# A change to a kernel

A Trainium2 kernel in raw Bass. Each change is traced through the code before it is run; then its result is given, and at the end why.

## The inputs

The reference program's inputs, by name, type and shape:

~~~text
x: float32 [64, 64, 256]
itok_B_0_15: int32 [64]
itok_B_6_14: int32 [64]
L0_cond_down_W: float32 [64, 256]
L0_cond_down_b: float32 [64]
L0_cond_up_W: float32 [256, 64]
L0_cond_up_b: float32 [256]
L0_cond_expert_W: float32 [16, 64, 64]
L0_cond_expert_b: float32 [16, 64]
L0_cond_domain_emb: float32 [16, 64]
L0_cond_ln_gamma: float32 [256]
L0_cond_ln_beta: float32 [256]
L1_cond_ln_g: float32 [256]
L1_cond_ln_b: float32 [256]
L1_cond_subj_emb: float32 [32, 64]
L1_cond_hyp_w1: float32 [64, 128]
L1_cond_hyp_b1: float32 [128]
L1_cond_hyp_w2: float32 [128, 128]
L1_cond_hyp_b2: float32 [128]
L1_cond_sty_w1: float32 [128, 64]
L1_cond_sty_b1: float32 [64]
L1_cond_sty_w2: float32 [64, 512]
L1_cond_sty_b2: float32 [512]
L1_cond_router_w: float32 [256, 8]
L1_cond_exp_w1: float32 [8, 256, 1024]
L1_cond_exp_b1: float32 [8, 1024]
L1_cond_exp_w2: float32 [8, 1024, 256]
L1_cond_exp_b2: float32 [8, 256]
~~~

## The kernel

This version passes the check below. Parts that the changes do not touch are left out, as marked.

~~~python
from contextlib import ExitStack
import concourse.bass as bass
from concourse import mybir
F32 = mybir.dt.float32
F16 = mybir.dt.float16
I32 = mybir.dt.int32
U32 = mybir.dt.uint32
ALU = mybir.AluOpType
ACT = mybir.ActivationFunctionType
AX = mybir.AxisListType.X
P = 128
ITEMS, T, D = 64, 64, 256
A, ADAPTERS = 64, 16
SUBJECTS, SE, SH = 32, 64, 128
EXPERTS, FF = 8, 1024
TOKENS = ITEMS * T
DC = D // P
FC = FF // P
GROUP = 512
# ... lines 20 to 22 left out
SUB = 2
SLOTS = SUB * P
WHOLE = 2 * TOKENS // SLOTS
HALF = EXPERTS - 1
TILES = WHOLE + HALF
QUEUE = TOKENS + SLOTS
IDLE = EXPERTS * QUEUE
NONE_ROW = ADAPTERS
CHUNK = 1024
CHUNKS = 2 * EXPERTS * DC * FF // CHUNK
# ... lines 33 to 38 left out
W2_AT = EXPERTS * DC * FF
# ... lines 40 to 48 left out
ROW_TOKEN, ROW_DIFF, ROW_FIRST, ROW = 2 * D, 2 * D + 2, 2 * D + 4, 2 * D + 8
LN_G, LN_B, HYP_B1, HYP_B2, STY_B2, B1 = 0, DC, 2 * DC, 2 * DC + 1, 2 * DC + 2, 4 * DC + 2
FEATURE_COLS = B1 + EXPERTS * FC
class At:
    def __init__(self, h, c=0):
        self.g = h * 2 + c
        self.par = c % 2
        self.half = h + c // 2
def wait(eng, sem, value):
    if not isinstance(value, int) or value > 0:
        eng.wait_ge(sem, value)
def wait_apart(eng, held, *waits):
    waits = [(sem, value if isinstance(value, int) else eng.to_reg(value)) for sem, value in waits]
    if not isinstance(waits[0][1], int):
        eng.wait_ge(held, 1)
    for sem, value in waits:
        wait(eng, sem, value)
# ... lines 66 to 71 left out
def build(nc, x, ids, subject_ids, down_w, down_b, up_w, up_b, adapter_w, adapter_b, domain_emb,
# ... lines 73 to 77 left out
    queues = nc.dram_tensor("queues", (IDLE + SLOTS, ROW // 2), U32, kind="Internal").ap()
    with ExitStack() as whole:
        def sem(name):
            return whole.enter_context(nc.semaphore(name))
        def keep(name, shape, dt):
            return whole.enter_context(nc.sbuf_tensor(name, shape, dt))
        w_high = keep("w_high", [P, CHUNKS * CHUNK], F16)
        w_low = keep("w_low", [P, CHUNKS * CHUNK], F16)
        feat = keep("feat", [P, FEATURE_COLS], F32)
        ident16 = keep("ident16", [P, P], F16)
        tile_expert = keep("tile_expert", [1, TILES], I32)
        tile_row = keep("tile_row", [1, TILES], I32)
        tile_expert_f = keep("tile_expert_f", [P, TILES], F32)
        banks = whole.enter_context(nc.psum_tensor("banks", [P, 8, 512], F32))
        program(nc, sem, locals())
def program(nc, sem, env):
    (x_rows, ids, subject_ids, down_w, down_b, up_w, up_b, adapter_w, adapter_b, domain_emb, gamma0,
     beta0, subj_emb, hyp_w1, hyp_w2, sty_w1, sty_b1, sty_w2, feature, router_w, expert_w, out_rows,
     spare_rows, queues) = (env[n] for n in (
         "x_rows", "ids", "subject_ids", "down_w", "down_b", "up_w", "up_b", "adapter_w",
         "adapter_b", "domain_emb", "gamma0", "beta0", "subj_emb", "hyp_w1", "hyp_w2", "sty_w1",
         "sty_b1", "sty_w2", "feature", "router_w", "expert_w", "out_rows", "spare_rows", "queues"))
    out, exp_b2 = env["out"], env["exp_b2"]
    w_high, w_low, feat, ident16, tile_expert, tile_row, tile_expert_f, banks = (
        env[n] for n in ("w_high", "w_low", "feat", "ident16", "tile_expert", "tile_row",
                         "tile_expert_f", "banks"))
    with ExitStack() as ctx:
# ... lines 105 to 110 left out
        row_no = sb("row_no", [P, ITEMS // 2], U32)
        expert_no = sb("expert_no", [P, EXPERTS])
        queue_start = sb("queue_start", [P, EXPERTS])
        earlier16 = sb("earlier16", [P, P], F16)
        ones16 = sb("ones16", [P, P], F16)
        dw = sb("dw", [P, DC, A])
        ab = sb("ab", [A, 2])
        uw = sb("uw", [A + 1, D])
        g0 = sb("g0", [P, D])
        b0 = sb("b0", [P, D])
# ... lines 121 to 124 left out
        h_rows = sb("h_rows", [P, 2, GT, ROW], F16)
        b2 = sb("b2", [P, EXPERTS * D])
        rT = sb("rT", [P, 2, 2 * DC * SLOTS], F16)
        stage = sb("stage", [P, STAGES, CHUNK])
        xb = sb("xb", [P, 2, GT, D])
        rb = sb("rb", [P, 2, GT, D])
        nb = sb("nb", [P, GT, D])
        xT = sb("xT", [P, DC, GROUP])
        hT = sb("hT", [P, DC, GROUP])
# ... lines 134 to 148 left out
        pad_row = sb("pad_row", [P, ROW], F16)
        tile_no = sb("tile_no", [P, TILES])
# ... lines 151 to 155 left out
        top_at = sb("top_at", [P, GT, 8], U32)
        choice = sb("choice", [P, GT, 2])
        mask = sb("mask", [P, GT, 2, EXPERTS])
        chosen = sb("chosen", [P, GT, EXPERTS], F16)
        chosen_sum = sb("chosen_sum", [P, GT, EXPERTS], F16)
        place = sb("place", [P, GT, EXPERTS])
        slot_f = sb("slot_f", [P, GT, 2])
        slot = sb("slot", [P, 2, GT, 2], U32)
        fields = sb("fields", [P, 2, SUB, ROW - ROW_TOKEN], F16)
        token = sb("token", [P, 2, SUB], U32)
        gate = sb("gate", [P, 2, SUB])
        ratio = sb("ratio", [P, SUB])
        norm = sb("norm", [P, SUB])
        share = sb("share", [P, SUB])
        wrows = w_low[:, ROWS_AT * CHUNK:CHUNKS * CHUNK].bitcast(F32)
        wsel = w_low[0:A, ADAPTERS_AT * CHUNK:ROWS_AT * CHUNK].bitcast(F32)
        table_rows = adapter_w.rearrange("n (o a) -> (n o) a", a=A)
        scratch = w_high[:, 24 * CHUNK:32 * CHUNK].bitcast(F32)
        at = [0]
        def scr(rows, cols):
            at[0] += cols
            return scratch[0:rows, at[0] - cols:at[0]]
# ... lines 178 to 190 left out
        sw2 = scr(SH // 2, 2 * D)
# ... lines 192 to 201 left out
        zero_out = hT[:, 0, 0:D]
        earlier = hT[:, 1, 0:P]
        first_tokens = hT[:, 1, P:P + 2 * GT].rearrange("p (a t) -> p a t", t=GT)
        spare_no = hT[:, 1, P + 2 * GT:P + 2 * GT + 1]
        MOST = max(EARLY, WHOLE - EARLY)
        G = MOST * EXPERTS
# ... lines 208 to 210 left out
        def per_expert(k, n=1):
            at = G + 2 * MOST + k * EXPERTS
            return tabs[:, at:at + n * EXPERTS]
# ... lines 214 to 217 left out
        def normed(i):
            return xT if i.g == GROUPS - 1 else hT
        def float_field(rows, at):
            return rows[:, :, at:at + 2].bitcast(F32).rearrange("p t o -> p (t o)")
        def token_field(rows, flat):
            field = rows[:, :, ROW_TOKEN:ROW_TOKEN + 2] if len(rows.shape) == 3 else rows[:, :, :, ROW_TOKEN:ROW_TOKEN + 2]
            return field.bitcast(I32).rearrange(flat)
        ps_x = banks[:, 0:2, :]
        def ps_n(i):
            return banks[:, 4:6, :] if i.g == GROUPS - 1 else ps_x
        ps_u = banks[:, 2:4, :].rearrange("p a b -> p (a b)").rearrange("p (t d) -> p t d", d=D)
        ps_h = banks[:, 4:6, :].rearrange("p a b -> p (a b)").rearrange("p (t d) -> p t d", d=D)
        ps_down = banks[0:A, 6, :]
        def ps_lg(i):
            return banks[:, 6 if i.g < FIRST else 4, 0:GT * EXPERTS].rearrange("p (t e) -> p t e", e=EXPERTS)
        ps_dom = banks[0:A, 7, :]
        def ps_rank(i):
            return banks[:, 7 if i.g < FIRST else 4, 0:GT * EXPERTS].rearrange("p (t e) -> p t e", e=EXPERTS)
        def ps_style(c):
            return banks[:, 5, (4 + c) * ITEMS:(5 + c) * ITEMS]
        def ps_count(k):
            return banks[:, 6 if k == 0 else 5, 0:EXPERTS]
        ids_loaded, down_loaded = sem("ids_loaded"), sem("down_loaded")
        early_loaded, late_loaded = sem("early_loaded"), sem("late_loaded")
        pool_consts, cleared_zero = sem("pool_consts"), sem("cleared_zero")
        rows_cleared, rows_numbered, filled = sem("rows_cleared"), sem("rows_numbered"), sem("filled")
        hot_ready, part_ready, rows_known = sem("hot_ready"), sem("part_ready"), sem("rows_known")
        rows_loaded = [sem(f"rows_loaded{g}") for g in range(GROUPS)]
        rows_turned, adapters_copied = sem("rows_turned"), sem("adapters_copied")
        net_done, net_ready, style_step, lnz_ready = (
            sem("net_done"), sem("net_ready"), sem("style_step"), sem("lnz_ready"))
        dom_row, spare_stored = sem("dom_row"), sem("spare_stored")
        x_loaded = [sem("x_loaded0"), sem("x_loaded1")]
        x1_stored = [sem("x1_stored0"), sem("x1_stored1")]
        stage_loaded = [sem(f"stage_loaded{s}") for s in range(STAGES)]
        (xT_done, xT_ready, down_done, act_ready, adapt_done, dom_ready, up_done, st0_ready,
         mv0_ready, ve0_ready, rs0_ready, centred_ready, x1_ready, st1_ready, mv1_ready, ve1_ready,
         rs1_ready, shift1_ready, n_ready, nT_done, hT_ready) = (sem(n) for n in (
             "xT_done", "xT_ready", "down_done", "act_ready", "adapt_done", "dom_ready", "up_done",
             "st0_ready", "mv0_ready", "ve0_ready", "rs0_ready", "centred_ready",
             "x1_ready", "st1_ready", "mv1_ready", "ve1_ready", "rs1_ready", "shift1_ready",
             "n_ready", "nT_done", "hT_ready"))
        (stT_ready, varT_ready, rsT_ready, scaled_ready, h_ready, h_rest_ready, logits_done,
         logits_copied, back_done, high_ready, low_ready) = (sem(n) for n in (
             "stT_ready", "varT_ready", "rsT_ready", "scaled_ready",
             "h_ready", "h_rest_ready", "logits_done", "logits_copied", "back_done", "high_ready", "low_ready"))
        aff_ready = [sem("aff_ready0"), sem("aff_ready1")]
        w_high_ready, w_low_ready = sem("w_high_ready"), sem("w_low_ready")
        (top_ready, top_at_ready, choice_ready, mask_ready, chosen_ready, rank_done, sum_ready,
         place_ready, picked_ready, slot_f_ready, slots_known) = (sem(n) for n in (
             "top_ready", "top_at_ready", "choice_ready", "mask_ready", "chosen_ready", "rank_done",
             "sum_ready", "place_ready", "picked_ready", "slot_f_ready", "slots_known"))
        scattered = [sem("scattered0"), sem("scattered1")]
        counted, counts_known, table_step = sem("counted"), sem("counts_known"), sem("table_step")
        early_known, late_known = sem("early_known"), sem("late_known")
        N_DOWN, N_EARLY, N_LATE = 2, 6, 8
        N_POOL = 13
        def iterations(body):
            for i in range(GROUPS):
                body(At(i // 2, i % 2))
        def back(i, n):
            g = i.g - n
            return At(g // 2, g % 2) if 0 <= g < GROUPS else None
        def chunks(i):
            start = sum(CUTS[:i.g])
            return [(q, q % STAGES, q // STAGES) for q in range(start, start + CUTS[i.g])]
        def fill_queue(eng, e):
            count = eng.value_load(counts[0:1, bass.ds(e, 1)], min_val=0, max_val=TOKENS)
            eng.dma_start(queues[bass.ds(e * QUEUE + count, SLOTS)].rearrange("(s p) d -> p s d", p=P),
                          bcast(pad_row[:].bitcast(U32), 1, [P, SUB, ROW // 2])).then_inc(filled, 16)
        hid = xb[:].rearrange("p a t d -> p (a t d)").rearrange("p (c s) -> p c s", s=SLOTS)
        split_room = stage[:].rearrange("p a n -> p (a n)").bitcast(F16).rearrange("p (v a c s) -> p v a c s", v=2, a=2, s=SLOTS)
        hid_high, hid_low = split_room[:, 0], split_room[:, 1]
# ... lines 291 to 299 stand in the diff
            sem(n) for n in ("in_done", "hid_ready", "split_high", "split_low",
                             "out_done", "y_ready"))
        ratio_ready, meta_taken, gate_step, gate_ready, gated, added = (
            sem(n) for n in ("ratio_ready", "meta_taken", "gate_step", "gate_ready", "gated", "added"))
        PAIRS = FC // 2
        class Tile(At):
            def __init__(self, h, c=0, sub=SUB):
                At.__init__(self, h, c)
                self.sub = sub
                self.rows = sub * P
                self.subs = self.g * SUB if sub == SUB else self.g + WHOLE * (SUB - 1)
        def half_tile(h, c=0):
            return Tile(h, c, 1)
# ... lines 313 to 318 stand in the diff
        def field(i, place, dt):
            at = place - ROW_TOKEN
            return fields[:, i.par, 0:i.sub, at:at + 2].bitcast(dt).rearrange("p s o -> p (s o)")
        def expert_of(eng, i):
            return eng.value_load(tile_expert[0:1, bass.ds(i.g, 1)], min_val=0, max_val=EXPERTS - 1)
        def tile(g):
            return Tile(g // 2, g % 2)
        LAST = GROUPS - 1
        last_group = At(LAST // 2, LAST % 2)
        group_before = At(FIRST // 2, FIRST % 2)
        last_early = At(COUNTED // 2, COUNTED % 2)
        last_chunks = At(GROUPS // 2, GROUPS % 2)
        with nc.Block() as block:
            @block.sync
            def _(sp):
                def of(rows, g):
                    return rows[g] if isinstance(g, int) else rows[bass.ds(g, 1)].rearrange("o p t d -> (o p) t d")
                def load_x(i):
                    sp.dma_start(xb[:, i.par], of(x_rows, i.g)).then_inc(x_loaded[i.par], 16)
                def store_x1(i):
                    sp.wait_ge(x1_ready, i.g + 1)
                    sp.dma_start(of(out_rows, i.g), rb[:, i.par]).then_inc(x1_stored[i.par], 16)
                def load_weights(i, some=slice(None)):
                    for q, slot, turn in chunks(i)[some]:
                        wait(sp, w_low_ready, q - STAGES + 1)
                        sp.dma_start(stage[:, slot], expert_w[q]).then_inc(stage_loaded[slot], 16)
                load_x(At(0, 0))
                for dst, src in ((dw[:], down_w), (ab[:, 0:1], down_b)):
                    sp.dma_start(dst, src).then_inc(down_loaded, 16)
                for dst, src in ((uw[0:A], up_w), (uw[A:A + 1], up_b)):
                    sp.dma_start(dst, src).then_inc(early_loaded, 16)
                load_weights(At(0, 0), slice(0, 2))
                for dst, src in ((g0[:], spread(gamma0, P)), (b0[:], spread(beta0, P)), (hw1, hyp_w1), (feat[:], feature),
                                 (hw2, hyp_w2), (sw1, sty_w1), (sw2, sty_w2), (rw[:], router_w)):
                    sp.dma_start(dst, src).then_inc(late_loaded, 16)
                sp.wait_ge(rows_loaded[0], GATHERS * 16)
                load_x(At(0, 1))
                load_weights(At(0, 0), slice(2, STAGES))
                def body(i):
                    if i.g == 1:
                        sp.wait_ge(cleared_zero, 1)
                        sp.dma_start(spare_rows, zero_out).then_inc(spare_stored, 16)
                        sp.wait_ge(rows_numbered, 2)
                        sp.dma_start(queues[IDLE:IDLE + SLOTS].rearrange("(s p) d -> p s d", p=P),
                                     bcast(pad_row[:].bitcast(U32), 1, [P, SUB, ROW // 2])).then_inc(filled, 16)
                    if i.g == 0:
                        return
                    s2 = back(i, 1)
                    if i.g == 1:
                        load_weights(i, slice(0, 2))
                    if i.g + 1 < GROUPS:
                        sp.wait_ge(up_done, s2.g + 1)
                        load_x(At(s2.half + 1, s2.par))
                    load_weights(i, slice(2 if i.g == 1 else 0, None))
                    store_x1(s2)
                    if i.g == 5:
                        sp.dma_start(b2[:], spread(exp_b2, P)).then_inc(b2_loaded, 16)
                iterations(body)
                load_weights(last_chunks)
                def load(i):
                    row = sp.value_load(tile_row[0:1, bass.ds(i.g, 1)], min_val=0, max_val=IDLE)
                    wait(sp, in_done, (i.g - 1) * PAIRS)
# ... lines 381 to 391 stand in the diff
                sp.wait_ge(early_known, 1)
                for par in range(2):
                    sp.wait_ge(scattered[par], (COUNTED + 1 - par) // 2 * GT * 2 * 16)
                load(tile(0))
                load(tile(1))
                store_x1(last_group)
                load(tile(2))
                load(tile(3))
                with sp.Fori(2, EARLY // 2 - 2) as h:
                    load(Tile(h, 0))
                    load(Tile(h, 1))
                load(tile(EARLY - 4))
                load(tile(EARLY - 3))
                sp.wait_ge(counts_known, 1)
                for e in range(EXPERTS // 2):
                    fill_queue(sp, e)
                load(tile(EARLY - 2))
                for e in range(EXPERTS // 2, EXPERTS):
                    fill_queue(sp, e)
                load(tile(EARLY - 1))
                sp.wait_ge(late_known, 1)
                for par in range(2):
                    sp.wait_ge(scattered[par], GROUPS // 2 * GT * 2 * 16)
                sp.wait_ge(filled, (EXPERTS + 1) * 16)
                with sp.Fori(EARLY // 2, WHOLE // 2) as h:
                    load(Tile(h, 0))
# ... lines 418 to 427 stand in the diff
                def iota(dst, pattern, base=0, channel=0):
                    return nc.gpsimd.iota(dst, pattern, base=base, channel_multiplier=channel,
                                          allow_small_or_imprecise_dtypes=True)
                iota(part_no[:], [[0, 1]], channel=1).then_inc(pool_consts, 1)
                nc.gpsimd.memset(ident[:], 0.0).then_inc(pool_consts, 1)
                pool.wait_ge(pool_consts, 2)
                nc.gpsimd.affine_select(out=ident[:], in_=ident[:], compare_op=ALU.not_equal, fill=1.0, base=0,
                                        pattern=[[-1, P]], channel_multiplier=1).then_inc(pool_consts, 1)
                nc.gpsimd.memset(minus_half[:], -0.5).then_inc(pool_consts, 1)
                nc.gpsimd.memset(item_add[:], 0.0).then_inc(pool_consts, 1)
                nc.gpsimd.memset(zero_out, 0.0).then_inc(cleared_zero, 1)
                nc.gpsimd.memset(earlier, 0.0).then_inc(pool_consts, 1)
                pool.wait_ge(pool_consts, 6)
                nc.gpsimd.affine_select(out=earlier, in_=earlier, compare_op=ALU.is_ge, fill=1.0, base=0,
                                        pattern=[[-1, P]], channel_multiplier=1).then_inc(pool_consts, 1)
                nc.gpsimd.tensor_copy(ident16[:], ident[:]).then_inc(pool_consts, 1)
                nc.gpsimd.memset(ones16[:], 1.0).then_inc(pool_consts, 1)
                pool.wait_ge(pool_consts, 7)
                nc.gpsimd.tensor_copy(earlier16[:], earlier).then_inc(pool_consts, 1)
                iota(expert_no[:], [[1, EXPERTS]]).then_inc(pool_consts, 1)
                iota(queue_start[:], [[QUEUE, EXPERTS]]).then_inc(pool_consts, 1)
                nc.gpsimd.memset(chosen_sum[:], 0.0).then_inc(pool_consts, 1)
                nc.gpsimd.memset(h_rows[:, :, :, ROW_TOKEN:ROW], 0.0).then_inc(rows_cleared, 1)
                nc.gpsimd.memset(pad_row[:], 0.0).then_inc(rows_cleared, 1)
                iota(first_tokens, [[GROUP, 2], [P, GT]], base=-2 * GROUP, channel=1).then_inc(rows_cleared, 1)
                iota(spare_no, [[0, 1]], base=TOKENS, channel=1).then_inc(rows_cleared, 1)
                iota(tile_no[:], [[1, TILES]]).then_inc(rows_cleared, 1)
                iota(tile_until[:], [[SLOTS, TOKENS // SLOTS]], base=SLOTS).then_inc(rows_cleared, 1)
                nc.gpsimd.memset(zeros[:], 0.0).then_inc(rows_cleared, 1)
                def rstd(g, rs, ve_sem, rs_sem):
                    pool.wait_ge(ve_sem, g + 1)
                    nc.gpsimd.tensor_tensor(rs[:], rs[:], minus_half[:, 0:GT], ALU.pow).then_inc(rs_sem, 1)
                SENDS = [(t, k) for t in range(GT) for k in range(2)]
                def scatter(i, sends):
                    wait_apart(pool, pool_consts, (slots_known, i.g + 1))
                    for t, k in sends:
                        nc.gpsimd.indirect_dma_start(
                            out=queues, out_offset=bass.IndirectOffsetOnAxis(ap=slot[:, i.par, t, k:k + 1], axis=0),
                            in_=h_rows[:, i.par, t, :].bitcast(U32), in_offset=None).then_inc(scattered[i.par], 16)
                def item_rstd(i):
                    pool.wait_ge(varT_ready, i.g + 1)
                    nc.gpsimd.tensor_tensor(rsT[:], varT[:], minus_half[:], ALU.pow).then_inc(rsT_ready, 1)
                def gather(g):
                    for n in range(g * GATHERS, (g + 1) * GATHERS):
                        nc.gpsimd.indirect_dma_start(
                            out=wrows[:, n * A:(n + 1) * A], out_offset=None, in_=table_rows,
                            in_offset=bass.IndirectOffsetOnAxis(ap=row_no[:, n:n + 1], axis=0)).then_inc(rows_loaded[g], 16)
                pool.wait_ge(rows_known, 2)
                for g in range(4):
                    gather(g)
                def body(i):
                    s2, s3, s4 = back(i, 1), back(i, 2), back(i, 3)
                    if s2 is not None:
                        rstd(s2.g, rs0, ve0_ready, rs0_ready)
                    if s3 is not None and s3.g < FIRST:
                        item_rstd(s3)
                    if s4 is not None:
                        scatter(s4, SENDS[:2])
                    if s2 is not None:
                        rstd(s2.g, rs1, ve1_ready, rs1_ready)
                    if s4 is not None:
                        scatter(s4, SENDS[2:])
                    if i.g == 1 or i.g == 2:
                        gather(2 * i.g + 2)
                        gather(2 * i.g + 3)
                iterations(body)
                def add_rows(i):
                    for s in range(i.sub):
                        wait_apart(pool, b2_loaded, (gated, i.subs + s + 1), (added, i.subs * 16))
                        nc.gpsimd.indirect_dma_start(
                            out=out, out_offset=bass.IndirectOffsetOnAxis(ap=token[:, i.par, s:s + 1], axis=0),
# ... lines 499 to 518 left out
                with pool.Fori(3, WHOLE // 2) as h:
                    add_rows(Tile(h, 0))
                    add_rows(Tile(h, 1))
                for g in range(WHOLE, TILES):
                    add_rows(half_tile(g // 2, g % 2))
            @block.tensor
            def _(pe):
# ... lines 526 to 540 left out
                def style_layer(k):
                    w, src, at, n = ((hw1, se_sb, 0, SH), (hw2, hy1, ITEMS, SH), (sw1, hy2, 2 * ITEMS, SH // 2))[k - 1]
                    pe.wait_ge(late_loaded, 16 * N_LATE)
                    pe.wait_ge(net_ready, k + 1)
                    nc.tensor.matmul(banks[0:n, 5, at:at + ITEMS], w, src, start=True, stop=True).then_inc(net_done, 1)
# ... lines 546 to 551 left out
                def into_features(i):
                    pe.wait_ge(x_loaded[i.par], (i.half + 1) * 16)
# ... lines 554 to 559 left out
                def adapter(i):
                    def add_item_rows():
                        wait_apart(pe, dom_row, (dom_ready, i.g))
                        wait(pe, place_ready, i.g - 2)
                        nc.tensor.matmul(ps_dom, item_add[:], bcast(ident[:, bass.ds(i.g * GI, GI)], 2, [P, GI, T]),
# ... lines 565 to 570 left out
                    for c in range(DC):
                        pe.wait_ge(xT_ready, i.g * DC + (c + 1))
                        last = nc.tensor.matmul(ps_down, dw[:, c, :], xT[:, c, :], start=(c == 0), stop=(c == DC - 1))
# ... lines 574 to 633 left out
                    pe.wait_ge(n_ready, i.g + 1)
                    pe.wait_ge(xT_ready, min(i.g + 2, GROUPS) * DC)
                    if i.g == LAST:
                        pe.wait_ge(low_ready, FIRST)
                    for c in range(DC):
                        for t in range(GT):
                            last = nc.tensor.transpose(ps_n(i)[:, c, t * P:(t + 1) * P], nb[:, t, c * P:(c + 1) * P], ident[:])
                        last.then_inc(nT_done, 1)
                def rank(i):
                    pe.wait_ge(chosen_ready, i.g + 1)
                    pe.wait_ge(dom_ready, upto(i.g, 3, GROUPS))
                    wait(pe, sum_ready, i.g)
                    if i.g >= FIRST:
                        pe.wait_ge(low_ready, i.g + 1)
                    nc.tensor.matmul(ps_rank(i), earlier16[:], chosen[:], start=True, stop=False)
                    for n in range(1, GT):
                        nc.tensor.matmul(ps_rank(i)[:, n:GT, :], ones16[:], chosen[:, 0:GT - n, :], start=False, stop=False)
                    for t in range(GT):
                        last = nc.tensor.matmul(ps_rank(i), ones16[:], bcast(chosen_sum[:, t, :], 1, [P, GT, EXPERTS]),
                                                start=False, stop=(t == GT - 1))
                    last.then_inc(rank_done, 1)
                def count(k, groups):
                    pe.wait_ge(sum_ready, groups)
                    if k == 0:
                        pe.wait_ge(logits_copied, FIRST)
                    if k == 1:
                        pe.wait_ge(low_ready, GROUPS)
                    for t in range(GT):
                        last = nc.tensor.matmul(ps_count(k), ones16[:], chosen_sum[:, t, :],
                                                start=(t == 0), stop=(t == GT - 1))
                    last.then_inc(counted, 1)
                def warm_up():
                    pe.wait_ge(pool_consts, 3)
                    for _ in range(WARM):
                        nc.tensor.matmul(banks[:, 7, 0:P], ident[:], ident[:], start=True, stop=True)
                warm_up()
                pe.wait_ge(pool_consts, N_POOL)
                def body(i):
                    s1, s2, s3 = back(i, 0), back(i, 1), back(i, 2)
                    into_features(s1)
                    if i.g == 1:
                        turn_rows(1)
                    adapter(s1)
                    if 0 < i.g < GROUPS - 1:
                        turn_rows(i.g + 1)
                    if s3 is not None:
                        unread(5)
                        route(s3)
                        back_rows(s3)
                    if s2 is not None:
                        normed_into_features(s2)
                    if i.g == LAST:
                        count(0, COUNTED)
                    if s3 is not None:
                        unread(6)
                        rank(s3)
                iterations(body)
                pe.wait_ge(low_ready, FIRST)
                for _ in range(KEPT_WARM):
                    nc.tensor.matmul(banks[:, 5, :], w_high[:, 0:P], w_high[:, 0:512], start=True, stop=True)
                held = [pe.alloc_register("even_expert"), pe.alloc_register("odd_expert")]
                def expert(i, load=False):
                    if load:
                        pe.reg_load(held[i.par], tile_expert[0:1, bass.ds(i.g, 1)])
# ... lines 698 to 706 stand in the diff
                        if c == 4 and isinstance(i.g, int) and i.g == 0:
                            pe.wait_ge(centred_ready, GROUPS * GT)
                        n = 0
# ... lines 710 to 716 stand in the diff
                            for w, v in ((high, 0), (high, 1), (low, 0)):
                                last = nc.tensor.matmul(ps_in(i, c), w, features(i)[:, v, k, :],
                                                        start=(n == 0), stop=(n == 3 * DC - 1))
                                n += 1
                        if c % 2 == 1:
                            last.then_inc(in_done, 1)
                def layer_out(i):
                    e = expert(i)
                    wait(pe, y_ready, i.g - 1)
                    for s in range(i.sub):
                        n = 0
                        for c in range(FC):
                            if s == 0 and c % 2 == 0:
                                pe.wait_ge(split_low, i.g * PAIRS + c // 2 + 1)
                            at = bass.ds(e * (FC * D) + (W2_AT + c * D), D)
                            for w, v in ((w_high, hid_high), (w_high, hid_low), (w_low, hid_high)):
                                last = nc.tensor.matmul(ps_out(i.par)[:, s, :], v[:, i.par, c, s * P:(s + 1) * P],
                                                        w[:, at], start=(n == 0), stop=(n == 3 * FC - 1))
                                n += 1
                    last.then_inc(out_done, 1)
                pe.wait_ge(early_known, 1)
                pe.wait_ge(w_low_ready, CHUNKS // 2)
                pe.wait_ge(hT_ready, LAST * DC)
                layer_in(tile(0))
                layer_in(tile(1))
                pe.wait_ge(w_low_ready, CHUNKS)
                layer_out(tile(0))
                normed_into_features(last_group)
                layer_in(tile(2))
                pe.wait_ge(place_ready, FIRST)
                layer_out(tile(1))
                route(group_before)
                layer_in(tile(3))
                back_rows(group_before)
                layer_out(tile(2))
                rank(group_before)
                layer_in(tile(4))
                layer_out(tile(3))
                route(last_group)
                layer_in(tile(5))
                back_rows(last_group)
                layer_out(tile(4))
                rank(last_group)
                layer_in(tile(6))
                layer_out(tile(5))
                count(1, GROUPS)
                layer_in(tile(7))
                layer_out(tile(6))
                with pe.Fori(4, EARLY // 2) as h:
                    for c in (0, 1):
                        layer_in(Tile(h, c))
                        layer_out(Tile(h, c - 1))
                pe.wait_ge(late_known, 1)
                with pe.Fori(EARLY // 2, WHOLE // 2) as h:
                    for c in (0, 1):
                        layer_in(Tile(h, c))
                        layer_out(Tile(h, c - 1))
                layer_in(half_tile(WHOLE // 2, 0))
                layer_out(Tile(WHOLE // 2, -1))
                layer_in(half_tile(WHOLE // 2, 1))
                layer_out(half_tile(WHOLE // 2, 0))
                for g in range(WHOLE + 2, TILES - 1):
                    layer_in(half_tile(g // 2, g % 2))
                    layer_out(half_tile(g // 2, g % 2 - 1))
                layer_out(half_tile(TILES // 2, -1))
                layer_in(half_tile(TILES // 2, 0))
                layer_out(half_tile(TILES // 2, 0))
            @block.scalar
            def _(sc):
# ... lines 786 to 792 left out
                def cut_high(i, some):
                    for q, slot, turn in chunks(i)[some]:
                        sc.wait_ge(stage_loaded[slot], (turn + 1) * 16)
                        nc.scalar.activation(w_high[:, bass.ds(q * CHUNK, CHUNK)], stage[:, slot], ACT.Copy,
                                             scale=WSCALE).then_inc(w_high_ready, 1)
                def features_out(i):
                    for c in range(DC):
                        sc.wait_ge(xT_done, i.g * DC + (c + 1))
                        wait(sc, down_done, i.g)
                        nc.scalar.activation(xT[:, c, :], ps_x[:, c, :], ACT.Copy).then_inc(xT_ready, 1)
# ... lines 803 to 823 left out
                def high(i):
# ... lines 825 to 827 left out
                    wait(sc, scattered[i.par], i.half * GT * 2 * 16)
                    nc.scalar.activation(h_rows[:, i.par, :, 0:D], ps_h, ACT.Copy).then_inc(high_ready, 1)
# ... lines 830 to 853 left out
                def body(i):
# ... lines 855 to 889 left out
                    if s3 is not None and s3.g < FIRST:
                        logits(s3)
                        high(s3)
# ... lines 893 to 901 left out
                def bias_relu(i):
                    e = expert_of(sc, i)
                    for c in range(FC):
                        if c % 2 == 0:
                            sc.wait_ge(in_done, i.g * PAIRS + c // 2 + 1)
                            wait(sc, split_low, (i.g - 1) * PAIRS + c // 2 + 1)
                        last = nc.scalar.activation(hid[:, c, 0:i.rows], ps_in(i, c), ACT.Relu,
                                                    scale=1.0 / WSCALE, bias=feat[:, bass.ds(e * FC + (B1 + c), 1)])
                        if c % 2 == 1:
                            last.then_inc(hid_ready, 1)
                def choice_ratio(i):
                    sc.wait_ge(fields_loaded[i.par], (i.half + 1) * 16)
                    wait(sc, gate_ready, i.g)
                    nc.scalar.activation(ratio[:, 0:i.sub], field(i, ROW_DIFF, F32), ACT.Exp).then_inc(ratio_ready, 1)
                def times_gate(i, before=None):
                    before = i.sub if before is None else before
# ... lines 918 to 920 left out
                    for s in range(i.sub):
# ... lines 922 to 938 left out
                high(group_before)
# ... lines 940 to 945 left out
                high(last_group)
# ... lines 947 to 951 left out
                with sc.Fori(4, EARLY // 2) as h:
# ... lines 953 to 956 left out
                with sc.Fori(EARLY // 2, WHOLE // 2) as h:
# ... lines 958 to 960 left out
                first_layer(half_tile(WHOLE // 2, 0))
                times_gate(Tile(WHOLE // 2, -1))
                first_layer(half_tile(WHOLE // 2, 1))
                times_gate(half_tile(WHOLE // 2, 0), before=SUB)
                with sc.Fori(WHOLE // 2 + 1, TILES // 2) as h:
                    for c in (0, 1):
                        first_layer(half_tile(h, c))
                        times_gate(half_tile(h, c - 1))
                times_gate(half_tile(TILES // 2, -1))
                first_layer(half_tile(TILES // 2, 0))
                times_gate(half_tile(TILES // 2, 0))
            @block.vector
            def _(dve):
# ... lines 974 to 990 left out
                for half, some in enumerate((slice(0, A), upper)):
                    of_half = idc[some].rearrange("p (n h) -> p h n", h=2)[:, half]
# ... lines 993 to 1046 left out
                def centre(i, t):
                    if t == 0:
                        dve.wait_ge(mv0_ready, i.g + 1)
                        wait(dve, x1_stored[i.par], i.half * 16)
# ... lines 1051 to 1075 left out
                def item_scale(i, c, k):
                    items = bass.ds(i.g * GI, GI)
# ... lines 1078 to 1100 left out
                def cut_low(i, some):
                    for q, slot, turn in chunks(i)[some]:
# ... lines 1103 to 1107 left out
                        w = bass.ds(q * CHUNK, CHUNK)
                        V.scalar_tensor_tensor(w_low[:, w], stage[:, slot], WSCALE, w_high[:, w], ALU.mult,
# ... lines 1110 to 1130 left out
                def low(i):
                    dve.wait_ge(high_ready, i.g + 1)
                    V.tensor_tensor(h_rows[:, i.par, :, D:2 * D], ps_h, h_rows[:, i.par, :, 0:D],
# ... lines 1134 to 1141 left out
                def place_rows(i, k):
                    if k == 0:
                        dve.wait_ge(rank_done, i.g + 1)
                        V.tensor_tensor(place[:], ps_rank(i), bcast(queue_start[:], 1, [P, GT, EXPERTS]),
                                        ALU.add).then_inc(place_ready, 1)
                        V.tensor_tensor(chosen_sum[:], chosen_sum[:], chosen[:], ALU.add).then_inc(sum_ready, 1)
                    if k == 1:
                        dve.wait_ge(place_ready, i.g + 1)
                        V.tensor_tensor(mask[:], mask[:], bcast(place[:], 2, [P, GT, 2, EXPERTS]),
# ... lines 1151 to 1159 left out
                q, rest, whole, half, early, room = (per_expert(k) for k in (4, 13, 14, 15, 16, 17))
# ... lines 1161 to 1168 left out
                def tile_table(number, at, tiles, rows, begin):
                    some = slice(at, at + tiles)
                    no = tile_no[:, 0:tiles]
                    row, used, expert = line(0)[:, 0:tiles], line(1)[:, 0:tiles], tile_expert_f[:, some]
# ... lines 1173 to 1178 left out
                    link(V.tensor_reduce(row, g, AX, ALU.add))
                    link(V.tensor_scalar(expert, row, -1.0, None, ALU.add))
                    V.tensor_copy(tile_expert[:, some], expert[0:1])
                    link(V.scalar_tensor_tensor(offset, first, -float(rows), begin, ALU.mult, ALU.add))
                    link(V.tensor_tensor(g, bcast(expert, 2, GRID), bcast(expert_no[:], 1, GRID), ALU.is_equal))
                    link(V.tensor_tensor(g, g, bcast(offset, 1, GRID), ALU.mult))
                    link(V.tensor_reduce(row, g, AX, ALU.add))
                    link(V.scalar_tensor_tensor(row, no, float(rows), row, ALU.mult, ALU.add))
                    link(V.tensor_scalar(used, no, end[:, EXPERTS - 1:EXPERTS], None, ALU.is_lt))
                    link(V.scalar_tensor_tensor(row, row, -float(IDLE), used, ALU.add, ALU.mult))
                    return V.tensor_scalar(tile_row[:, some], row[0:1], float(IDLE), None, ALU.add)
# ... lines 1190 to 1212 left out
                def body(i):
# ... lines 1214 to 1272 left out
                    step(s3, low)
                    step(s3, row_fields)
                iterations(body)
                def late_tiles():
# ... lines 1277 to 1284 left out
                    link(V.scalar_tensor_tensor(taken[:, big_small], scanned[:, big_small], float(WHOLE), parts[:, big_small],
# ... lines 1286 to 1289 left out
                    link(V.scalar_tensor_tensor(half, big, 2.0, small, ALU.mult, ALU.add))
                def late_whole_table():
                    link(V.tensor_tensor(rest, whole, early, ALU.subtract))
                    link(V.scalar_tensor_tensor(half_rows, early, float(SLOTS), queue_start[:], ALU.mult, ALU.add))
                    link(tile_table(rest, EARLY, WHOLE - EARLY, SLOTS, half_rows))
                def late_half_table():
                    link(V.scalar_tensor_tensor(half_rows, whole, float(SLOTS), queue_start[:], ALU.mult, ALU.add))
                    tile_table(half, WHOLE, HALF, P, half_rows).then_inc(late_known, 1)
                    dve.wait_ge(late_known, 1)
                def split(i, pair):
                    n = i.g * PAIRS + pair + 1
# ... lines 1301 to 1303 left out
                    r = slice(0, i.rows)
# ... lines 1305 to 1308 left out
                def gates(i, before=None):
                    n = slice(0, i.sub)
                    before = i.sub if before is None else before
                    dve.wait_ge(ratio_ready, i.g + 1)
                    wait(dve, added, (i.subs - before) * 16)
                    V.tensor_copy(token[:, i.par, n], field(i, ROW_TOKEN, U32))
                    V.scalar_tensor_tensor(share[:, n], field(i, ROW_FIRST, F32), tile_expert_f[:, bass.ds(i.g, 1)],
                                           ratio[:, n], ALU.is_equal, ALU.max).then_inc(meta_taken, 1)
# ... lines 1317 to 1320 left out
                    dve.wait_ge(meta_taken, i.g + 1)
                    V.tensor_tensor(gate[:, i.par, n], norm[:, n], share[:, n], ALU.mult).then_inc(gate_ready, 1)
                def add_bias(i):
                    e = expert_of(dve, i)
                    dve.wait_ge(out_done, i.g + 1)
                    wait(dve, gated, i.subs)
                    for s in range(i.sub):
                        last = V.scalar_tensor_tensor(yb[:, s, :], ps_out(i.par)[:, s, :], 1.0 / WSCALE,
                                                      b2[:, bass.ds(e * D, D)], ALU.mult, ALU.add)
                    last.then_inc(y_ready, 1)
                def splits(i):
                    for pair in range(PAIRS):
# ... lines 1333 to 1345 left out
                def routes(i):
# ... lines 1347 to 1351 left out
                    low(i)
# ... lines 1353 to 1396 left out
                with dve.Fori(4, EARLY // 2) as h:
# ... lines 1398 to 1401 left out
                with dve.Fori(EARLY // 2, WHOLE // 2) as h:
# ... lines 1403 to 1406 left out
                splits(half_tile(WHOLE // 2, 0))
                add_bias(Tile(WHOLE // 2, -1))
                gates(half_tile(WHOLE // 2, 0), before=SUB)
                splits(half_tile(WHOLE // 2, 1))
                add_bias(half_tile(WHOLE // 2, 0))
                gates(half_tile(WHOLE // 2, 1))
                with dve.Fori(WHOLE // 2 + 1, TILES // 2) as h:
                    for c in (0, 1):
                        splits(half_tile(h, c))
                        add_bias(half_tile(h, c - 1))
                        gates(half_tile(h, c))
                add_bias(half_tile(TILES // 2, -1))
                splits(half_tile(TILES // 2, 0))
                gates(half_tile(TILES // 2, 0))
                add_bias(half_tile(TILES // 2, 0))
def kernel(**inputs):
# ... lines 1423 to 1430 left out
    w1 = moe["exp_w1"].reshape(EXPERTS, DC, P, FF).reshape(EXPERTS * DC, P, FF)
    w2 = moe["exp_w2"].reshape(EXPERTS, FC, P, D).transpose(0, 2, 1, 3).reshape(EXPERTS, P, DC, CHUNK)
    w2 = w2.transpose(0, 2, 1, 3).reshape(EXPERTS * DC, P, CHUNK)
    arrays = {
        "x": v["x"].reshape(TOKENS, D),
# ... lines 1436 to 1440 left out
        "up_b": adapter["up_b"].reshape(1, D),
# ... lines 1442 to 1445 left out
        "gamma0": adapter["ln_gamma"].reshape(1, D),
        "beta0": adapter["ln_beta"].reshape(1, D),
# ... lines 1448 to 1457 left out
        "exp_b2": moe["exp_b2"].reshape(1, EXPERTS * D),
# ... lines 1459 to 1463 left out
    out = nc.dram_tensor("out", (TOKENS + P, D), F32, kind="ExternalOutput").ap()
    build(nc, **args, out=out)
    result = run_bass_kernel_spmd(nc, [arrays], core_ids=[0])
    return result.results[0]["out"][:TOKENS].reshape(ITEMS, T, D)
~~~

## The check

Each version is built for the chip and then run in the instruction-level simulator with its race detector on. The run must end, and the outputs must be finite and agree with the reference within bounds. A version can fail by a data race, a semaphore race, a deadlock, NaN or inf, wrong values, a read of memory that it has not written, or a refusal by the build. The simulator fills memory that was never written with NaN and refuses most reads of bytes that still belong to an earlier tile.

## Change 1, to the kernel above

~~~diff
--- before.py
+++ after.py
@@ -291,9 +291,10 @@
         yb = act_all[:].rearrange("p (s d) -> p s d", d=D)
         yg = nb[:].rearrange("p (a s) d -> p a s d", a=2)
         b2_loaded = sem("b2_loaded")
-        half_weights = [flat[:, 0:2 * DC * FF].rearrange("p (v n) -> p v n", v=2) for flat in (
+        half_weights = [(flat[:, 0:DC * FF], flat[:, DC * FF:2 * DC * FF]) for flat in (
             rb[:].rearrange("p a t d -> p (a t d)").bitcast(F16), h_rows[:].rearrange("p a t o -> p (a t o)"))]
-        half_loaded = [sem("half_loaded0"), sem("half_loaded1")]
+        half_weights.append([one[:].rearrange("p c n -> p (c n)").bitcast(F16) for one in (xT, hT)])
+        half_loaded = [sem(f"half_loaded{k}") for k in range(3)]
         features_loaded = [sem("features_loaded0"), sem("features_loaded1")]
         fields_loaded = [sem("fields_loaded0"), sem("fields_loaded1")]
         in_done, hid_ready, split_high, split_low, out_done, y_ready = (
@@ -313,6 +314,10 @@
         def ps_in(i, c):
             return banks[:, c // 2, (c % 2) * SLOTS:(c % 2) * SLOTS + i.rows]
         def features(i):
+            if i.sub < SUB:
+                q = i.g - WHOLE
+                return rT[:, q // 2 % 2, q % 2 * 2 * DC * P:(q % 2 + 1) * 2 * DC * P].rearrange(
+                    "p (v k s) -> p v k s", v=2, k=DC)
             return rT[:, i.par, 0:2 * DC * i.rows].rearrange("p (v k s) -> p v k s", v=2, k=DC)
         def ps_out(par):
             return banks[:, 6 + par, :].rearrange("p (s d) -> p s d", d=D)
@@ -381,11 +386,20 @@
                     sp.dma_start_transpose(features(i).rearrange("p v k s -> p (v k) s"),
                                            queues[bass.ds(row, i.rows), 0:D].bitcast(F16)
                                            ).then_inc(features_loaded[i.par], 16)
-                    if i.sub < SUB:
-                        of_expert = bass.ds(expert_of(sp, i) * (DC * FF), DC * FF)
-                        for v, w in enumerate((w_high, w_low)):
-                            sp.dma_start(half_weights[i.par][:, v], w[:, of_expert]).then_inc(half_loaded[i.par], 16)
                     wait(sp, meta_taken, i.g - 1)
+                    sp.dma_start(fields[:, i.par, 0:i.sub].bitcast(U32),
+                                 queues[bass.ds(row, i.rows), D:ROW // 2].rearrange("(s p) d -> p s d", p=P)
+                                 ).then_inc(fields_loaded[i.par], 16)
+                def load_half(i):
+                    row = sp.value_load(tile_row[0:1, i.g:i.g + 1], min_val=0, max_val=IDLE)
+                    of_expert = bass.ds(expert_of(sp, i) * (DC * FF), DC * FF)
+                    k = (i.g - WHOLE) % 3
+                    sp.wait_ge(in_done, max(i.g - 2, WHOLE - 1) * PAIRS)
+                    sp.dma_start_transpose(features(i).rearrange("p v k s -> p (v k) s"),
+                                           queues[bass.ds(row, i.rows), 0:D].bitcast(F16)).then_inc(half_loaded[k], 16)
+                    for place, w in zip(half_weights[k], (w_high, w_low)):
+                        sp.dma_start(place, w[:, of_expert]).then_inc(half_loaded[k], 16)
+                    sp.wait_ge(meta_taken, i.g - 1)
                     sp.dma_start(fields[:, i.par, 0:i.sub].bitcast(U32),
                                  queues[bass.ds(row, i.rows), D:ROW // 2].rearrange("(s p) d -> p s d", p=P)
                                  ).then_inc(fields_loaded[i.par], 16)
@@ -418,10 +432,8 @@
                     load(Tile(h, 1))
                 for par in range(2):
                     sp.wait_ge(x1_stored[par], GROUPS // 2 * 16)
-                with sp.Fori(WHOLE // 2, TILES // 2) as h:
-                    load(half_tile(h, 0))
-                    load(half_tile(h, 1))
-                load(half_tile(TILES // 2, 0))
+                for g in range(WHOLE, TILES):
+                    load_half(half_tile(g // 2, g % 2))
                 sp.wait_ge(added, (WHOLE * SUB + HALF) * 16)
             @block.gpsimd
             def _(pool):
@@ -698,9 +710,11 @@
                     return pe.snap(held[i.par], min_val=0, max_val=EXPERTS - 1)
                 def layer_in(i):
                     e = expert(i, load=True)
-                    pe.wait_ge(features_loaded[i.par], (i.half + 1) * 16)
                     if i.sub < SUB:
-                        pe.wait_ge(half_loaded[i.par], (i.half - WHOLE // 2 + 1) * 32)
+                        turn, place = divmod(i.g - WHOLE, 3)
+                        pe.wait_ge(half_loaded[place], (turn + 1) * 48)
+                    else:
+                        pe.wait_ge(features_loaded[i.par], (i.half + 1) * 16)
                     for c in range(FC):
                         if c % 2 == 0:
                             wait(pe, hid_ready, (i.g - 1) * PAIRS + c // 2 + 1)
@@ -710,7 +724,7 @@
                         for k in range(DC):
                             if i.sub < SUB:
                                 at = slice(k * FF + c * P, k * FF + (c + 1) * P)
-                                high, low = half_weights[i.par][:, 0, at], half_weights[i.par][:, 1, at]
+                                high, low = (w[:, at] for w in half_weights[(i.g - WHOLE) % 3])
                             else:
                                 at = bass.ds(e * (DC * FF) + (k * FF + c * P), P)
                                 high, low = w_high[:, at], w_low[:, at]
~~~

### Trace

1. The hunks in order.
 - Hunk 1: `half_weights` becomes pairs of flat views over `rb` and `h_rows`, plus a third pair over `xT` and `hT`; `half_loaded` grows from two semaphores to three.
 - Hunk 2: `features(i)` for half tiles uses quarter slots of `rT`.
 - Hunk 3: the weight DMAs leave `load`; `load_half` is new, with `in_done` and `meta_taken` waits, and all of transpose and weights count on `half_loaded[k]`.
 - Hunk 4: the `sp.Fori` over half tiles becomes a Python loop.
 - Hunk 5: `layer_in` waits for 48 on `half_loaded` for half tiles and for `features_loaded` otherwise.
 - Hunk 6: weights are picked by `(i.g - WHOLE) % 3`.

2. Constants: TOKENS = 4096, SLOTS = 256, WHOLE = 32, HALF = 7, TILES = 39, FC = 8, PAIRS = 4, DC*FF = 2048. Half tiles are g = 32..38.

3. Sizes of the weight places. With GT = 4 from GROUP / P, `rb` holds 2*4*256 F32, which is 4096 F16. `h_rows` holds 2*4*520 = 4160 F16. Both cover `flat[:, DC * FF:2 * DC * FF]`, up to 4096. `xT` and `hT` are `[P, DC, GROUP]` F32, 1024 words or 2048 F16, exactly one half of the pair each. `w[:, at]` reaches (k=1, c=7) 1024+1024 = 2048. No new buffer is allocated, so space is unchanged. All are F16 in SBUF, legal as stationary or moving operand beside F16 features.

4. Does the pair unpack properly? `half_weights[2]` is a list of two views, and `high, low = (w[:, at] for w in ...)` yields two values at once. `zip(half_weights[k], (w_high, w_low))` puts high in the first and low in the second, matching the read. In `layer_in` every PE half tile has an integer `i.g`: 32, 33, `range(34, 38)`, then 38. `divmod` and the list index are therefore on integers. The two `Fori` over half tiles that remain, on ScalarE and VectorE, print no call of `features` or `half_weights`; they read `hid`, `ps_in` and `fields`.

5. `rT` slots: `rT` is `[P, 2, 1024]` F16, and a half tile needs 2*2*128 = 512. q=0 gives rT[0] 0:512, q=1 rT[0] 512:1024, q=2 rT[1] 0:512, q=3 rT[1] 512:1024, q=4 wraps to the first, q=5 and 6 follow. Byte offset 1024 keeps the 32-byte alignment the Trainium skill asks of a DMA transpose destination; it also asks for 2-byte elements, and F16 fits.

6. Is a slot overwritten while PE reads it? The wait is `sp.wait_ge(in_done, max(i.g - 2, WHOLE - 1) * PAIRS)`. Tile g is finished with its first layer when `in_done` reaches (g+1)*4, since `last.then_inc(in_done, 1)` falls on odd c, four times a tile.
 - g=32: 124, tiles to 30 done. rT[0] was tile 30's. Free.
 - g=33: 124, rT[0] upper half, also tile 30's. Tile 31 may still read rT[1], untouched.
 - g=34: 128, tile 31 done, rT[1] free.
 - g=35: 132, tile 32 done; rT[1] upper half was tile 31's.
 - g=36: 136, tile 33 done; slot 0 was tile 32's.
 - g=37: 140; slot 1 was tile 33's. g=38: 144; slot 2 was tile 34's, done at 140.
 MATMULs complete in order on PE by the Trainium skill's tensor engine page, so the increment covers the earlier reads.

7. Weight places: k = 0,1,2,0,1,2,0 for g = 32..38. g=35 overwrites tile 32's weights and needs 132: met by its wait of 33*4. g=36 overwrites 33's, needs 136: 34*4. g=37 needs 140: 35*4. g=38 needs 144: 36*4. Each is exact, with no slack and no gap.

8. First use of each place. `rb` at g=32 and `h_rows` at g=33 come after `sp.wait_ge(x1_stored[par], GROUPS // 2 * 16)` and after the full `scattered` waits; those two are kept. `xT` and `hT` are new: who last touches them? `normed` chooses `xT` for the last group and `hT` before it. The PE readers `route` and `back_rows` of `last_group` both stand before `layer_in(tile(6))`. The first DMA there is g=34, after `in_done` 128, hence after tile 31. Their writers had to precede those reads.

9. Could some other engine still use `hT` or `xT`? `zero_out` is read by the store to `spare_rows`, `first_tokens`, `earlier` and `spare_no` are early; the later hidden features overwrite the same `hT` bytes long before. The lines that guard this first overwrite are left out, and they are unaltered. VectorE table work ends before `late_known`, which `sp` waits for. `tabs` is defined in left-out lines, but its last table use also precedes `late_known`. Second-layer operands are `hid` over `xb`, `split_room` over `stage`, `yb` over `act_all` and `yg` over `nb`: none is `xT` or `hT`.

10. Semaphore sums. Three DMAs per tile add 16 each to `half_loaded[k]`, so 48 per turn. The Trainium skill's DMA page warns that an intermediate count proves nothing when DMAs share a semaphore. Here PE waits for the complete sum, `(turn + 1) * 48`. Can the next turn's increments arrive early? g=35 is issued after `in_done` 132, which PE raises only after passing its wait of 48 on place 0; g=38 likewise follows the wait for 96. No mixing.

11. `features_loaded` now counts whole tiles only. PE's wait `(i.half + 1) * 16` reaches 16*16 for g=30 and 31, which is what `load` issues per parity. Half tiles no longer wait on it in the printed code. A left-out waiter, if any, cannot be judged.

12. `fields`: `sp.wait_ge(meta_taken, i.g - 1)` means tile g-2 has been copied out, so its parity is free. `fields_loaded[i.par]` still gets 16 per tile; ScalarE's `(i.half + 1) * 16` gives 17*16 at g=32, which is 16 whole tiles plus this one. Holds to g=38, 20*16.

13. Can `sp` block for ever? At g it needs `meta_taken` g-1, hence fields of g-2, already issued. Its `in_done` demand reaches tiles up to g-3, whose loads are issued earlier. Nothing waited for lies later on `sp`. The closing `added` wait is unchanged.

14. Source bytes: `w_high` and `w_low` expert slices are cut long before; PE's `w_low_ready` wait of CHUNKS precedes `in_done` 124. `queues` rows follow `late_known`, `scattered` and `filled`. `tile_expert` and `tile_row` up to column 38 are written before `late_known`. Transposes still come from SP alone, so the corruption of two transpose streams does not arise from this change.

15. Unrolling on `sp`: seven tiles give fourteen `value_load` calls where the loop and tail had six. Is that too many registers? The same queue already unrolls eight whole loads and eight `fill_queue` calls. How the builder allots registers is not shown, so some doubt stays. The one extra semaphore is small against the 256 on the core, of which some are reserved.

16. Weighing. The riskiest new access is the weight DMA into `xT` and `hT` at g=34; `sp.wait_ge(in_done, max(i.g - 2, WHOLE - 1) * PAIRS)` places it after tile 31 and so after the last route. The three-way rotation is met exactly by the same line. No fault was found; the remaining doubts are unseen aliases and register use. The forecast is a pass.

Verdict before the run: it passes the check (chance of passing: 83 in 100).

### Result

The version passed the check. It also gave the right result on a Trainium2 chip.

## Why change 1 passed

A near version failed with a data race:

~~~text
RaceCondition: Single-core race (core 0)
WRITE(rT) without proper synchronization with prior op READ(rT) which is PE instruction #3602, but this WRITE is only synchronized with PE instructions through #3557. The current op is SDMA packets on HWDGE queue of SP (qSPDynamicHW) engines 0,1,2,3,4,5,6,7,8,9,10,11,12,13,14,15 (#135 on engine 0).
Prior Instruction I-5551 :  PE Matmult out=[dt.float32@banks_set+1792:[[4096, 128], [1, 256]]] in=[dt.float16@rT_set:[[2048, 128], [1, 256]], dt.float16@w_low_set:R[PE_tmp_5549][[32768, 128], [1, 128]]] start_tensor_calc=False stop_tensor_calc=False tile_size=(128, 128) tile_position=(0, 0) 
[cut]
~~~

From that version to this one:

~~~diff
--- before.py
+++ after.py
@@ -395,5 +395,5 @@
                     of_expert = bass.ds(expert_of(sp, i) * (DC * FF), DC * FF)
                     k = (i.g - WHOLE) % 3
-                    sp.wait_ge(in_done, (i.g - 2) * PAIRS)
+                    sp.wait_ge(in_done, max(i.g - 2, WHOLE - 1) * PAIRS)
                     sp.dma_start_transpose(features(i).rearrange("p v k s -> p (v k) s"),
                                            queues[bass.ds(row, i.rows), 0:D].bitcast(F16)).then_inc(half_loaded[k], 16)
~~~

The likeliest place to break was the first half tile's transpose into `rT`. A whole tile fills all 1024 columns of `rT[:, i.par]`, so tile 32, with q = 0, writes columns 0:512 of the half that tile 30 read. Tile 30's first layer ends when `in_done` reaches 31 * 4 = 124.

`sp.wait_ge(in_done, max(i.g - 2, WHOLE - 1) * PAIRS)` asks for exactly 124 at g = 32.

The near version's `(i.g - 2) * PAIRS` asked for 120, which covers tiles only up to 29. For g = 33 and later both forms give the same value, so g = 32 is the only trip that differs.

The message fits. The write is an SP DMA into `rT`. The prior read streams 256 columns, so it is a whole tile, with `w_low`. Its output at 1792 = 3 * 512 + 256 is c = 7, the tile's last column block, and the `rT` operand shows no offset, as for parity 0. The message does not print tile numbers, but the arithmetic leaves tile 30.

The deciding rule comes from the code, `in_done` counting four per tile, and from the message: a DMA's write into bytes that PE reads must be synchronized with PE's last read of them.

The rotation through three weight places is met by the same wait, as at g = 35: 132 for tile 32.

The trace in hindsight. Step 6 decided it with "g=32: 124, tiles to 30 done", the one trip on which the near version differs.

Step 13 has a false sentence: "Its `in_done` demand reaches tiles up to g-3". At g = 32 the value 124 demands tile 30, which is g-2; g-3 holds from 33 on. Tile 30's load still stands earlier on SP, so nothing blocks.

Steps 8, 9 and 11 rested partly on left-out lines: what `route` and `back_rows` read, where `tabs` lies, and other waiters on `features_loaded`. The pass settles these, and step 15's register doubt, for the simulator and the build. The chip run gave the right result as well.

To carry over. When a change re-cuts a buffer into smaller slots, check the first trips separately: the bytes there were last read under the old layout, so the steady-state wait of the new rotation may be one tile short.
